# A change to a kernel

A Trainium2 kernel in raw Bass. Each change is traced through the code before it is run; then its result is given, and at the end why.

## The inputs

From the reference program:

~~~python
kernel_name = 'mk_xattn_ffn_d4_seqx_r8_94c0ba'
~~~

The reference program's inputs, by name, type and shape:

~~~text
x: float32 [32, 64, 128]
ctx_1024: float32 [32, 64, 128]
L0_xattn_ln1_g: float32 [128]
L0_xattn_ln1_b: float32 [128]
L0_xattn_ln2_g: float32 [128]
L0_xattn_ln2_b: float32 [128]
L0_xattn_Wq: float32 [128, 1024]
L0_xattn_Wkv: float32 [128, 2048]
L0_xattn_Wo: float32 [1024, 128]
L0_ffn_ln_gamma: float32 [128]
L0_ffn_ln_beta: float32 [128]
L0_ffn_fc1_q: int32 [128, 512]
L0_ffn_fc1_scales: float32 [1, 512]
L0_ffn_fc1_bias: float32 [512]
L0_ffn_fc2_q: int32 [512, 128]
L0_ffn_fc2_scales: float32 [4, 128]
L0_ffn_fc2_bias: float32 [128]
L1_xattn_Wq: float32 [128, 128]
L1_xattn_bq: float32 [128]
L1_xattn_Wk: float32 [128, 128]
L1_xattn_bk: float32 [128]
L1_xattn_Wv: float32 [128, 128]
L1_xattn_bv: float32 [128]
L1_xattn_Wo: float32 [128, 128]
L1_xattn_bo: float32 [128]
L1_ffn_w_r1: float32 [128, 32]
L1_ffn_b_r1: float32 [32]
L1_ffn_w_r2: float32 [32, 8]
L1_ffn_b_r2: float32 [8]
L1_ffn_w_h1: float32 [128, 32]
L1_ffn_b_h1: float32 [32]
L1_ffn_w_h2: float32 [32, 1]
L1_ffn_b_h2: float32 [1]
L1_ffn_expert_w1: float32 [8, 256, 64]
L1_ffn_expert_b1: float32 [8, 64]
L1_ffn_expert_w2: float32 [8, 64, 384]
L1_ffn_expert_b2: float32 [8, 384]
L1_ffn_w_s1: float32 [256, 64]
L1_ffn_b_s1: float32 [64]
L1_ffn_w_s2: float32 [64, 384]
L1_ffn_b_s2: float32 [384]
L1_ffn_shared_weight: float32 []
L1_ffn_w_f1: float32 [128, 256]
L1_ffn_b_f1: float32 [256]
L1_ffn_w_f2: float32 [256, 128]
L1_ffn_b_f2: float32 [128]
L1_ffn_integration_weight: float32 [128]
L1_ffn_mu: float32 [128]
L2_xattn_Wq: float32 [128, 128]
L2_xattn_bq: float32 [128]
L2_xattn_Wk: float32 [128, 128]
L2_xattn_bk: float32 [128]
L2_xattn_Wv: float32 [128, 128]
L2_xattn_bv: float32 [128]
L2_xattn_Wo: float32 [128, 128]
L2_xattn_bo: float32 [128]
L2_ffn_W_in: float32 [128, 512]
L2_ffn_b_in: float32 [512]
L2_ffn_W_out: float32 [512, 128]
L2_ffn_b_out: float32 [128]
L3_xattn_Wq: float32 [128, 128]
L3_xattn_bq: float32 [128]
L3_xattn_Wk: float32 [128, 128]
L3_xattn_bk: float32 [128]
L3_xattn_Wv: float32 [128, 128]
L3_xattn_bv: float32 [128]
L3_xattn_Wo: float32 [128, 128]
L3_xattn_bo: float32 [128]
L3_ffn_gate_w: float32 [8, 128]
L3_ffn_weight: float32 [8, 128, 128]
~~~

## The kernel

This version passes the check below. Parts that the changes do not touch are left out, as marked.

~~~python
from contextlib import ExitStack
import numpy as np
import concourse.bass as bass
from concourse import mybir
F32 = mybir.dt.float32
BF16 = mybir.dt.bfloat16
I32 = mybir.dt.int32
U32 = mybir.dt.uint32
ALU = mybir.AluOpType
ACT = mybir.ActivationFunctionType
AX = mybir.AxisListType
B, S, D = 32, 64, 128
P = 128
TILES = B * S // P
# ... lines 15 to 22 left out
FC = F0 // P
E, HE = 8, 64
EC = E * HE // P
C1 = 512
# ... lines 27 to 57 left out
        self.at, self.banks, self.per_pair = {}, banks or {}, None
    def bank(self, job, t):
        b = self.banks[job]
        return b[t.n] if isinstance(b, dict) else b[t.n % 2]
    def before(self, job, t, more=0):
# ... lines 63 to 68 left out
    at, n = {}, 0
    for name, width in parts:
        at[name] = (n, width)
# ... lines 72 to 80 left out
ROWS, NROWS = pack([("f0_b2", D), ("a1_bo", D), ("a2_bo", D), ("a3_bo", D), ("f2_bo", D),
# ... lines 82 to 87 left out
MASKS = ("A0", "B0", "A1", "B1", "A2", "B2", "AB")
# ... lines 89 to 94 left out
def build(nc, A, out, stop=99):
    banks = Banks()
    ctx = ExitStack()
    with ctx:
        def sb(name, shape, dt=F32):
            return ctx.enter_context(nc.sbuf_tensor(name, shape, dt))
        sems = {}
        def sem(name):
            if name not in sems:
                sems[name] = ctx.enter_context(nc.semaphore(name))
            return sems[name]
# ... lines 106 to 108 left out
        ctx_tok = sb("ctx_tok", [P, TILES * D])
        vecs = sb("vecs", [P, NVECS])
        rows = sb("rows", [P, NROWS])
# ... lines 112 to 120 left out
        def col(table, at, name, i=0, n=1):
            s, _ = at[name]
# ... lines 123 to 131 left out
        def mat(table, at, name):
            s, n = at[name]
            return table[:, s:s + n]
# ... lines 135 to 141 left out
        f0w1 = sb("f0w1", [P, F0])
        f0w2 = sb("f0w2", [P, FC, D])
# ... lines 144 to 150 left out
        f1_lb = sb("f1_lb", [P, 2, 3, C1])
# ... lines 152 to 161 left out
        ARENA = 17 * 1024 + 256
        arena = sb("arena", [P, ARENA])
# ... lines 164 to 176 left out
        def ps(k, n=512, m=0):
            return psum[:, k, m:m + n]
        full = [sem(f"bank_full{k}") for k in range(BANKS)]
        free = [sem(f"bank_free{k}") for k in range(BANKS)]
# ... lines 181 to 185 left out
        def filled(eng, plan, job, t):
            eng.wait_ge(full[plan.bank(job, t)], plan.before(job, t, 1))
        def stored(eng, plan, job, t):
            eng.wait_ge(free[plan.bank(job, t)], plan.before(job, t, 2))
# ... lines 190 to 200 left out
        loaded = {name: sem(f"loaded_{name}") for name, _, _ in LOADS + LATER}
# ... lines 202 to 207 left out
        def sp_load_be2(sp):
# ... lines 209 to 214 left out
            for n in range(2):
                for h in range(2):
                    sp.dma_start(masks[E * n:E * (n + 1), n:6:2, h, :], sel[:, 1 - h:EC - h, h, :]).then_inc(loaded_sel, 16)
                sp.dma_start(masks[E * n:E * (n + 1), 6, n, :], sel[:, n * (EC - 1), n, :]).then_inc(loaded_sel, 16)
# ... lines 219 to 221 left out
        def sp_load_w1f(sp):
            def put(name, src, rows=slice(0, P), a=0, width=None):
                s0, s1 = W1S[name][0], W1F[src][0]
                n = width or W1F[src][1]
                sp.dma_start(w1f[rows, s0 + a:s0 + a + n], A["w1f"][0:rows.stop - rows.start, s1:s1 + n]).then_inc(loaded_w1f, 16)
# ... lines 227 to 230 left out
            for w in range(2):
                sp.dma_start(to[:, w, 0:EC - 1, 0, :], src[:, w, 1:EC, 0, :]).then_inc(loaded_w1f, 16)
                sp.dma_start(to[:, w, EC - 1, 0, :], src[:, w, 0, 0, :]).then_inc(loaded_w1f, 16)
# ... lines 234 to 254 left out
            sp.dma_start(be1[low, 0:EC - 1], A["vecs"][low, b0 + 1:b0 + EC]).then_inc(loaded_w1f, 16)
            sp.dma_start(be1[low, EC - 1:2 * EC - 1], A["vecs"][low, b0:b0 + EC]).then_inc(loaded_w1f, 16)
            sp.dma_start(be1[high, 0:EC], A["vecs"][high, b0:b0 + EC]).then_inc(loaded_w1f, 16)
# ... lines 258 to 263 left out
        consts_ready = sem("consts_ready")
        bqs_ready = sem("bqs_ready")
        f0w_ready = sem("f0w_ready")
        f0_int = sem("f0_int")
        f1_derived_ready = sem("f1_derived_ready")
        sw_tanh = sem("sw_tanh")
        derived_step = sem("derived_step")
        zeroed = sem("zeroed")
        loaded_be2, loaded_sel, loaded_w1f = sem("loaded_be2"), sem("loaded_sel"), sem("loaded_w1f")
        T0 = At(0)
        def pool_setup(pool):
            for k in range(BANKS):
                pool.memset(epsv[:, 0:1] if k % 2 == 0 else epsv[:, 1:2], EPS if k % 2 == 0 else -0.5) \
                    .then_inc(free[k], 1) if k < 2 else pool.sem_inc(free[k], 1)
# ... lines 278 to 297 left out
        def act_setup(act):
            act.preload_act_table(ACT.Exp)
            for c in range(4):
                filled(act, setup_plan, f"A{c}", T0)
                nc.scalar.activation(sclA[:, 8 * (c // 2) + c % 2:8 * (c // 2) + 8:2, :], ps(c).rearrange("p (h d) -> p h d", h=4), ACT.Copy, scale=1.0 / 8.0).then_inc(free[c], 1)
        def act_setup_rest(act):
            nc.scalar.activation(dv("tanh"), vec("shared"), ACT.Tanh, scale=0.5).then_inc(sw_tanh, 1)
            for n, scale in enumerate((D ** -0.5, DH2 ** -0.5, DH2 ** -0.5)):
                nc.scalar.activation(bqs[:, n:n + 1], vec(f"a{n + 1}_bq"), ACT.Copy, scale=scale).then_inc(bqs_ready, 1)
        blank, blank_ready = yln[:, 1, NORMS - 1, :], sem("blank_ready")
# ... lines 308 to 319 left out
        def dve_setup_f0(dve):
            have(dve, "w0q", "rows", "vecs")
            nc.vector.tensor_scalar(hb1[:, :], col(vecs, VECS, "f0_b1", 0, FC), 0.5, None, ALU.mult)
            nc.vector.tensor_copy(f0w1[:, :], w0q[:, 0, :]).then_inc(f0_int, 1)
            nc.vector.tensor_copy(f0w2[:, :, :], w0q[:, 1, :]).then_inc(f0_int, 1)
            nc.vector.tensor_scalar(f0hb[:, :], mat(rows, ROWS, "f0_b2"), 0.5, None, ALU.mult).then_inc(f0_int, 1)
            dve.wait_ge(f0_int, 2)
            nc.vector.scalar_tensor_tensor(out=f0w1[:, :], in0=f0w1[:, :], scalar=-128.0, in1=mat(rows, ROWS, "f0_s1"),
                                           op0=ALU.add, op1=ALU.mult).then_inc(f0w_ready, 1)
            nc.vector.tensor_scalar(f0w2[:, :, :], f0w2[:, :, :], -128.0, 0.25, ALU.add, ALU.mult).then_inc(f0_int, 1)
            dve.wait_ge(f0_int, 4)
            nc.vector.tensor_tensor(f0w2[:, :, :].rearrange("p c d -> p (c d)"), f0w2[:, :, :].rearrange("p c d -> p (c d)"),
                                    mat(rows, ROWS, "f0_s2"), ALU.mult).then_inc(f0w_ready, 1)
        def dve_pieces(i):
            def piece(dve):
# ... lines 335 to 341 left out
                if i == 1:
# ... lines 343 to 349 left out
                    nc.vector.tensor_scalar(dv("sw"), dv("tanh"), 0.5, 0.5, ALU.mult, ALU.add).then_inc(f1_derived_ready, 1)
# ... lines 351 to 364 left out
        class Norm:
            def __init__(self, name, i):
                self.i, self.tiles = i, 0
                self.stats_done, self.var_done, self.eps_added, self.rstd_done, self.y_ready = (
                    sem(f"{name}_{x}") for x in ("stats", "var", "eps", "rstd", "y"))
            def take(self):
                self.tiles += TILES
                return self.tiles - TILES
# ... lines 373 to 395 left out
        def carry(eng, name):
            eng.sem_inc(sem(f"{name}_carried"), 1)
# ... lines 398 to 410 left out
        class Tail:
            def __init__(self, plan, bias, double=False, affine=None, ready=None, job="lnt", norm=None):
# ... lines 413 to 419 left out
                self.bias_added = sem(f"bias_added{self.l}")
# ... lines 421 to 478 left out
            def store(self, act, t):
# ... lines 480 to 487 left out
                if self.ready is not None:
                    stored(act, self.plan, self.job, t)
                    act.sem_inc(self.ready, 1)
# ... lines 491 to 527 left out
        tail_a0 = Tail(a0, ["y", f0hb[:, :]], double=True, affine="f0", ready=sem("a0_lnT_ready"))
        tail_f0 = Tail(a0, [mat(rows, ROWS, "a1_bo")], job="l1", norm=normD)
        tail_a1 = Tail(a0, [], job="l2", norm=normE, ready=sem("a1_lnT_ready"))
# ... lines 531 to 541 left out
        a0_max = sem("a0_max")
        a0_rsum = sem("a0_rsum")
        a0_probs = sem("a0_probs")
        hT0 = carve(FC * P).rearrange("p (c t) -> p c t", c=FC)
        z0 = carve(FC * P).rearrange("p (c t) -> p c t", c=FC)
        f0_silu = sem("f0_silu")
# ... lines 548 to 551 left out
        a1_max, a1_rsum, a1_probs = (sem(f"a1_{x}") for x in ("max", "rsum", "probs"))
        crow = sb("crow", [P, 2, D])
        crow_ready = sem("crow_ready")
# ... lines 555 to 593 left out
        def front_pe(pe, kind, n_tile):
# ... lines 595 to 708 left out
            if kind == "ou":
                u, k = a1_slot(t), a0.bank("ou", t)
                fill(pe, a0, "ou", t)
                stored(pe, a0, "att", t)
                nc.tensor.matmul(ps(k, D), y1[u], wgt(1, "o"), start=True, stop=True).then_inc(full[k], 1)
        def exps(act, t, b):
# ... lines 715 to 717 left out
            for half in range(2):
                k = a0.bank(f"s{b}{'ab'[half]}", t)
                for j in range(4):
                    g = 4 * half + j
                    m = nc.scalar.activation(e0[:, b, g, :], ps(k, P, j * P), ACT.Exp, bias=negmax0[:, b, g:g + 1],
                                             accum_out=sum0[:, b, g:g + 1])
                m.then_inc(free[k], 1)
        def front_act(act, kind, n_tile):
# ... lines 726 to 738 left out
            if kind == "qk":
                u, k = a1_slot(t), a0.bank("qk", t)
                if t.n == 0:
                    act.wait_ge(bqs_ready, 3)
                filled(act, a0, "qk", t)
# ... lines 744 to 747 left out
            if kind == "e1":
# ... lines 749 to 751 left out
                nc.scalar.activation(e1[u], ps(k, P), ACT.Exp, bias=sm1[:, u, 0:1], accum_out=sm1[:, u, 1:2]) \
# ... lines 753 to 755 left out
            if kind == "pt":
                u, k = a1_slot(t), a0.bank("pt", t)
                filled(act, a0, "pt", t)
                nc.scalar.activation(pT1[u], ps(k, P), ACT.Copy).then_inc(free[k], 1)
            if kind == "turn0":
                k = a0.bank("t0a", t)
                filled(act, a0, "t0a", t)
                nc.scalar.activation(pT0[:, 0, 0:4, :], ps(k), ACT.Copy).then_inc(free[k], 1)
            if kind == "key":
                k = a0.bank("key", t)
                filled(act, a0, "key", t)
                nc.scalar.activation(kvk[:, t.n % 2, :, :], ps(k, 2 * P), ACT.Copy).then_inc(free[k], 1)
# ... lines 768 to 776 left out
            if kind == "lnt":
                tail_a0.store(act, t)
            if kind == "u0":
                for half in range(2):
                    k = a0.bank(f"u0{'ab'[half]}", t)
                    filled(act, a0, f"u0{'ab'[half]}", t)
                    nc.scalar.activation(u0T[:, t.n % 2, 8 * half:8 * half + 8, 0 * S:1 * S],
                                         ps(k).rearrange("p (h q) -> p h q", h=8), ACT.Copy).then_inc(free[k], 1)
            if kind == "l1":
                tail_f0.store(act, t)
            if kind == "turn1":
                k = a0.bank("t1a", t)
                filled(act, a0, "t1a", t)
                nc.scalar.activation(pT0[:, 1, 0:4, :], ps(k), ACT.Copy).then_inc(free[k], 1)
            if kind == "l2":
                tail_a1.store(act, t)
            if kind == "u1":
                for half in range(2):
                    k = a0.bank(f"u1{'ab'[half]}", t)
                    filled(act, a0, f"u1{'ab'[half]}", t)
                    nc.scalar.activation(u0T[:, t.n % 2, 8 * half:8 * half + 8, 1 * S:2 * S],
                                         ps(k).rearrange("p (h q) -> p h q", h=8), ACT.Copy).then_inc(free[k], 1)
        def products_act(act):
            for c in range(4):
                filled(act, a0, f"B{c}", T0)
                nc.scalar.activation(prjB[:, 8 * (c // 2) + c % 2:8 * (c // 2) + 8:2, :], ps(4 + c).rearrange("p (h d) -> p h d", h=4), ACT.Copy) \
# ... lines 803 to 823 left out
        def front_dve(dve, kind, n_tile):
            t = At(n_tile)
            if kind == "add2":
                tail_a1.add(dve, t, job="ou")
# ... lines 828 to 848 left out
            if kind == "ctx":
                if t.n == 0:
                    have(dve, "ctx_tok")
                if t.n == EARLY // D:
                    have(dve, "ctx_rest")
                normC.stats(dve, cols(ctx_tok, t), t, 0)
# ... lines 855 to 882 left out
            if kind == "ctx apply":
                normC.apply(dve, cols(ctx_tok, t), t, 0)
                norm02.apply(dve, yln[:, t.n % 2, norm0.i, :], t, 0)
            if kind == "att":
                u, k = a1_slot(t), a0.bank("att", t)
                filled(dve, a0, "att", t)
# ... lines 889 to 929 left out
        def rows_pe(pe):
            fill(pe, a0, "crow", T0)
            have(pe, "wa", "vecs")
            for n in (2, 3):
                m = nc.tensor.matmul(ps(a0.bank("crow", T0), D, (n - 2) * D), vec(f"a{n}_bv").to_broadcast((P, P)), mat(wa, WA, f"a{n}o"), start=True, stop=True)
            m.then_inc(full[a0.bank("crow", T0)], 1)
        def rows_dve(dve):
            filled(dve, a0, "crow", T0)
            have(dve, "rows")
            for n in (2, 3):
                m = nc.vector.tensor_tensor(crow[:, n - 2, :], ps(a0.bank("crow", T0), D, (n - 2) * D), mat(rows, ROWS, f"a{n}_bo"), ALU.add)
                m.then_inc(crow_ready, 1)
            dve.wait_ge(crow_ready, 2)
            dve.sem_inc(free[a0.bank("crow", T0)], 1)
# ... lines 944 to 976 left out
        TC = C1 // P
        N1 = B * S // C1
        SRC = ("s", "A", "B")
        ITER = range(2)
        ALPHA, BETA, GATE = range(3)
        SIDE = {"A": slice(0, HE), "B": slice(HE, P)}
        def turns():
            return [((0, 0), None, 1, None), ((1, 0), (0, 0), None, None), ((0, 1), (1, 0), None, None), ((1, 1), (0, 1), 2, None),
                    ((2, 0), (1, 1), 3, 0), ((3, 0), (2, 0), None, 1), ((2, 1), (3, 0), None, None), ((3, 1), (2, 1), None, None)]
        def pe_turn(new, old, routed, ended):
            def at(kind, arg=None):
                return [(kind, *new, arg)]
            def of(kind):
                return [(kind, *old, None)] if old else []
            first = [] if new[0] or new[1] else [("R", 0, 0, None)]
            order = first + (at("O") if new[1] == 0 and new[0] else []) + at("H", 0) + at("H", 1)
            order += [("L", 0, 0, None)] + at("H", 2) + at("H", 3) + at("H", "s") + [("R", 1, 0, None)] + at("O") if first else []
            if new[1] == 0:
                order += at("M", "A0") + at("M", "B0")
# ... lines 996 to 1003 stand in the diff
            if new[1] == 0:
                order += of("ha") + of("G") + at("W") + at("B", GATE) + at("X", GATE)
            else:
                order += at("B", GATE) + at("X", GATE) + of("ha") + of("G") + at("B", ALPHA) + at("X", ALPHA)
            return order
        def act_turn(new, old, routed, ended):
            def at(kind, arg=None):
                return [(kind, *new, arg)]
# ... lines 1012 to 1019 stand in the diff
                order += of("ha") + at("D") + at("W") + routing + at("C", GATE)
            else:
                order += at("D") + routing + at("C", GATE) + of("ha") + at("C", ALPHA)
            return order
        def dve_turn(new, old, routed, ended):
            def at(kind, arg=None):
                return [(kind, *new, arg)]
            def of(kind):
                return [(kind, *old, None)] if old else []
            first = [] if new[0] or new[1] else [("L", 0, 0, None), ("K", 0, 0, None)]
            order = first
            for m in MASKS:
                order = order + at("M", m)
            if old and old[1] == 0:
                order += of("V")
            order += [("L", 1, 0, None), ("K", 1, 0, None)] if first else []
            order += at("err") + at("clamp") + ([("L", routed, 0, None)] if routed and not first else [])
            routing = [("K", routed, 0, None)] if routed and not first else []
            if new[1] == 0:
# ... lines 1039 to 1043 left out
        def of_last(kind, arg=None):
            return (kind, LAST, 1, arg)
        def of_prev(kind):
            return (kind, PREV, 1, None)
        PE_END = [of_last("B", BETA), of_last("X", BETA), ("lnt0", 0), ("lnt0", 1), of_last("B", GATE), of_last("X", GATE),
                  ("lnt0", 2), ("lnt0", 3), of_last("B", ALPHA), of_last("X", ALPHA), of_prev("ha"), of_prev("G"), ("qk", 0), ("qk", 1),
                  ("s", 0), ("v", 0), of_last("F"), ("v", 1), of_last("ha"), ("s", 1), ("qk", 2), of_last("G"), ("lnt0", 4), of_prev("Z"),
                  ("t", 0), ("qk", 3), of_last("Z")]
        ACT_END = [of_last("C", BETA), ("lnt0", 0), ("lnt0", 1), of_last("D"), ("lnt0", 2), ("lnt0", 3), of_last("C", GATE),
                   of_last("C", ALPHA), of_prev("ha"), ("qk", 0), ("qk", 1), ("v", 0), of_last("F"), ("v", 1), of_last("ha"), ("exp table", 0),
                   ("qk", 2), ("s", 0), ("lnt0", 4), ("t", 0), ("qk", 3), ("s", 1)]
# ... lines 1055 to 1061 left out
        ATT_BANKS = {"s0": 0, "s1": 1, "s2": 2, "s3": 3, "lnt": 4, "v": 6, "ot": 7, "t1": 5, "t0": 4, "out": 7, "av": 6, "qk": 7, "lnt0": 5}
        ATT_PE = [("s", 4), ("lnt", 9), ("v", 5), ("ot", 7), ("t", 5), ("out", 7), ("av", 6), ("qk", 2), ("lnt0", 1)]
        ATT_ACT = [("lnt", 9), ("v", 5), ("ot", 7), ("t", 5), ("qk", 2), ("lnt0", 1), ("s", 4)]
# ... lines 1065 to 1067 left out
        DRAIN_PE = [("lnt", 11), ("K", 0), ("av", 14), ("ot", 13), ("v", 15), ("t", 15), ("out", 13), ("lnt", 12), ("ot", 14), ("av", 15), ("out", 14),
                    ("ot", 15), ("out", 15), ("lnt", 13), ("K", 1), ("lnt", 14), ("V", 0), ("lnt", 15)]
        DRAIN_ACT = [("lnt", 11), ("ot", 13), ("v", 15), ("t", 15), ("ot", 14), ("Kh", 0), ("lnt", 12), ("Kh", 1), ("ot", 15), ("Kh", 2), ("lnt", 13),
                     ("Kh", 3), ("lnt", 14), ("Kh", 4), ("lnt", 15)]
        DRAIN_DVE = [("tail", 12), ("rsum", 14), ("av", 14), ("add", 13), ("stats", 13), ("largest", 0), ("rsum", 15), ("av", 15), ("add", 14),
                     ("stats", 14), ("tail", 13), ("add", 15), ("stats", 15), ("tail", 14), ("largest", 1), ("tail", 15), ("largest", 2)]
        DRAIN_BANKS = {("K", 0): 7, ("av", 14): 1, ("ot", 13): 3, ("out", 13): 3, ("lnt", 12): 0, ("ot", 14): 6, ("out", 14): 6, ("av", 15): 2, ("K", 1): 1,
                       ("ot", 15): 3, ("lnt", 13): 0, ("out", 15): 3, ("V", 0): 5, ("lnt", 14): 0, ("lnt", 15): 0}
        def drained(order, drain):
            rest = [x for x in drain if x[0] not in ("K", "V", "Kh", "largest")]
            at = order.index(rest[0])
            assert sorted(order[at:]) == sorted(rest), (order[at:], rest)
            return order[:at] + drain
        def att_steps(order, done=()):
# ... lines 1082 to 1085 left out
        def att_outputs(kind):
            return {"s": ["s0", "s1", "s2", "s3"], "t": ["t1", "t0"]}.get(kind, [kind])
        def outputs(x):
            kind, c, it, arg = x
            if kind == "H":
                return [f"h{it}{arg}"]
            if kind == "M":
                return [f"m{it}{arg}"]
            if kind == "B":
                return [f"c{it}A{arg}", f"c{it}B{arg}"]
            if kind == "X":
                return [f"c{it}s{p}" for p in shared_parts(it, arg)]
            return {"R": ["rh"], "L": ["lg"], "O": ["oh"], "W": ["cwA", "cwB"], "Z": ["xo"], "F": [f"hh{it}", f"f1{it}0", f"f1{it}1"],
                    "ha": [f"ha{it}"], "G": [f"f2{it}"]}[kind]
        def shared_parts(it, p):
            return {BETA: (BETA, GATE), GATE: (ALPHA,) if it else (), ALPHA: ()}[p]
        def front(kind, n):
            return ("front", kind, n)
        def of_first(kind, arg=None):
            return (kind, 0, 0, arg)
        PE_MIX = [front("qk", 11), front("h", 12), front("as", 11), of_first("R"), front("out", 15), of_first("H", 0), front("lnt", 13),
                  front("fo", 12), of_first("H", 1), front("pt", 11), of_first("L"), of_first("H", 2), front("att", 11), front("h", 13),
                  of_first("H", 3), front("l1", 12), front("ou", 11), of_first("H", "s"), front("l2", 10), front("lnt", 14), ("R", 1, 0, None),
                  front("fo", 13), of_first("O"), front("h", 14), of_first("M", "A0"), of_first("M", "B0"), front("l1", 13),
                  of_first("M", "A1"), of_first("M", "B1"), front("lnt", 15), of_first("M", "A2"), front("l2", 11), of_first("M", "B2"),
                  ("L", 1, 0, None), of_first("M", "AB"), front("fo", 14), front("h", 15), of_first("B", BETA), front("l1", 14),
                  of_first("X", BETA), front("qk", 12), of_first("W"), front("fo", 15), front("as", 12), of_first("B", GATE),
                  of_first("X", GATE), front("l1", 15)]
# ... lines 1114 to 1120 stand in the diff
                   front("att", 11), of_first("K"), front("silu", 13), front("again", 15), front("add2", 11), front("add1", 13),
                   front("again apply", 15), front("apply2", 11), of_first("M", "A0"), front("apply1", 13), of_first("M", "B0"),
                   of_first("M", "A1"), front("silu", 14), of_first("M", "B1"), of_first("M", "A2"), front("add1", 14), of_first("M", "B2"),
                   of_first("M", "AB"), ("L", 1, 0, None), front("apply1", 14), of_first("err"), front("silu", 15), ("K", 1, 0, None),
                   of_first("clamp"), front("as", 12), front("add1", 15), of_first("S"), front("apply1", 15), of_first("U"), front("p", 12),
                   of_first("E")]
        POOL_MIX = [("clear", 0), ("root2", 10), ("bias0", 14), ("root0", 15), ("root1", 12), ("again", 14), ("bias1", 12), ("again", 15),
                    ("bias0", 15), ("root2", 11), ("root1", 13), ("bias1", 13), ("root1", 14), ("bias1", 14), ("root1", 15), ("bias1", 15),
                    ("root2", 12), ("root2", 13), ("root2", 14), ("root2", 15)]
        LATE_TILES = {(1, 0): 13, (0, 1): 14, (1, 1): 15, (2, 0): 16}
        def put(order, new, at):
            out = []
            for x in order:
                out += [x]
                out += [front(kind, n) for after, kind, n in at if (x[:3] == (after[0], *new) and x[3] == after[1]) or after == x]
            return out
        def with_late(order, new, engine):
            n = LATE_TILES.get(new)
            if n is None:
# ... lines 1140 to 1146 stand in the diff
                          (("U", None), "p", n)]}[engine]
            if new == (2, 0):
                moves = {"pe": [(("R", 3, 0, None), ("B", *new, BETA))], "act": [], "dve": []}[engine]
                for x, after in moves:
                    order.remove(x)
                    order.insert(order.index(after) + 1, x)
            order = put(order, new, [x for x in at if x[2] < TILES])
            if engine == "act" and n < TILES:
                order = [("D", *new, n) if x == ("D", *new, None) else x for x in order]
            return order
        def until(order, end):
            return order[:order.index(end[0])] + end
        def whole(turn, mix, end, engine):
            order = mix + [x for at in turns()[1:] for x in with_late(turn(*at), at[0], engine)]
# ... lines 1161 to 1169 left out
        f1, small_jobs = Fills(), []
        turning = pe_order.index(of_prev("ha"))
        for i, x in enumerate(pe_order + a2_pe):
            if x[0] == "front":
# ... lines 1174 to 1181 left out
        f1_V = carve(2 * C1).rearrange("p (n t) -> p n t", n=2)
        f1_H = carve(2 * EC * C1).rearrange("p (n c t) -> p n c t", n=2, c=EC)
        f1_Hm = carve(2 * len(MASKS) * C1).rearrange("p (n k t) -> p n k t", n=2, k=len(MASKS))
        f1_bb = carve(2 * 3 * C1).rearrange("p (n s t) -> p n s t", n=2, s=3)
        f1_Hs = w0[:, 0:2 * C1].rearrange("p (n t) -> p n t", n=2)
        f1_cw = w0[:, 2 * C1:8 * C1].rearrange("p (n s t) -> p n s t", n=2, s=3)
        f1_tg = f1_H[:, :, 0:3, :]
# ... lines 1189 to 1195 left out
        f1_ixf = sb("f1_ixf", [P, 2, TC, 2])
        f1_ends = sb("f1_ends", [P, 2, 2, TC])
        f1_d = sb("f1_d", [P, 2, 2, TC])
        f1_th = sb("f1_th", [P, 2, TC])
        f1_w = sb("f1_w", [P, 2, TC, 2])
        f1_ohT, f1_oh = over(ctx_tok, [C1, TC * 96])
        f1_ohT = f1_ohT[0:96, :].bitcast(BF16).rearrange("p (n t) -> p n t", n=2)
        f1_oh = f1_oh.bitcast(BF16).rearrange("p (n i e) -> p n i e", n=2, i=TC)
# ... lines 1204 to 1211 stand in the diff
        def tiles_ready(eng, tail, t):
            eng.wait_ge(tail.ready, t.times(TC, TC))
        def w1(name, a=0, b=None, rows_=slice(0, P)):
            s0, n = W1S[name]
# ... lines 1216 to 1221 stand in the diff
            X = lnT[:, c * C1:(c + 1) * C1]
            def start(job):
                fill(pe, f1, job, t)
                if job == CLOCK_JOBS.get(kind):
                    keep_clock(pe, f1.bank(job, t), F1_CLOCK.get(x, 0))
                return f1.bank(job, t)
            if kind == "R":
                tiles_ready(pe, tail_a1, t)
# ... lines 1230 to 1237 left out
            if kind == "O":
                k = start("oh")
                pe.wait_ge(f1_onehot[n], nth(c, 1, 1))
# ... lines 1241 to 1248 left out
            if kind == "H":
                if arg == 0 and it:
                    pe.wait_ge(f1_x[n], nth(c, 2, 1))
                    pe.wait_ge(f1_v[n], nth(c, 1, 1))
                k = start(f"h{it}{arg}")
                a, wx, wv = (0, "s1x", "s1v") if arg == "s" else (arg * P, "e1x", "e1v")
                m = nc.tensor.matmul(ps(k), w1(wx, a, a + P), X, start=True, stop=it == 0)
                if it:
# ... lines 1257 to 1263 stand in the diff
            if kind == "B":
                for i, s in enumerate("AB"):
                    k = start(f"c{it}{s}{arg}")
# ... lines 1267 to 1278 stand in the diff
                    k, r = f1.bank(f"c{it}{s}{arg}", t), SIDE[s]
                    nc.tensor.matmul(ps(k), w1("e2", j, j + D, r), f1_Hm[r, n, len(MASKS) - 1, :], start=False, stop=True).then_inc(full[k], 1)
                for s, p in zip("AB", shared_parts(it, arg)):
                    k, r = start(f"c{it}s{p}"), SIDE[s]
                    nc.tensor.matmul(ps(k), w1("s2", p * D, (p + 1) * D, r), f1_Hs[r, n, :], start=True, stop=True).then_inc(full[k], 1)
            if kind == "F":
                k = start(f"hh{it}")
                pe.wait_ge(f1_xnext[n], nth(c, 2, it + 1))
# ... lines 1287 to 1289 left out
                    nc.tensor.matmul(ps(k), w1("f1", j * P, (j + 1) * P), f1_N[n], start=True, stop=True).then_inc(full[k], 1)
            if kind == "ha":
                k, r = start(f"ha{it}"), SIDE["B"]
# ... lines 1293 to 1300 left out
            if kind == "Z":
                k = start("xo")
                pe.wait_ge(f1_x[n], nth(c, 2, 2))
# ... lines 1304 to 1306 left out
        def f1_act(act, x):
            kind, c, it, arg = x
            t, n = At(c), c % 2
            def take(job):
                filled(act, f1, job, t)
                return f1.bank(job, t)
            if kind == "R":
                k = take("rh")
                nc.scalar.activation(f1_rb[:, n, :], psum[0:32, k, :], ACT.Gelu, bias=vec("b_r1")[0:32, :]).then_inc(free[k], 1)
            if kind == "K":
                act.wait_ge(f1_gap[n], nth(c, 1, 1))
                nc.scalar.activation(f1_th[:, n, :], f1_d[:, n, 1, :], ACT.Tanh).then_inc(f1_tanh[n], 1)
# ... lines 1319 to 1324 stand in the diff
                    nc.scalar.activation(f1_cw[:, n, 1 + s, :], ps(k), ACT.Identity, scale=dv("omsw")).then_inc(free[k], 1)
            if kind == "H":
                k = take(f"h{it}{arg}")
                o, b = (f1_Hs[:, n, :], col(v1f, VECS, "b_s1")) if arg == "s" else (f1_H[:, n, arg, :], be1[:, arg:arg + 1])
                nc.scalar.activation(o, ps(k), ACT.Gelu, bias=b).then_inc(free[k], 1)
            if kind == "C":
                jobs = [("A", arg), ("B", arg)] + [("s", p) for p in shared_parts(it, arg)]
                for s, p in jobs:
                    i = SRC.index(s)
                    k = take(f"c{it}{s}{p}")
                    if p == BETA:
                        m = nc.scalar.activation(f1_bb[:, n, i, :], ps(k), ACT.Identity, bias=vec("b_s2", BETA) if s == "s" else 0.0)
                    else:
                        o = f1_tg[:, n, i, :] if p == GATE else f1_ta[n][:, i, :]
                        bias = (dv("hbg") if p == GATE else dv("hba")) if s == "s" else 0.0
                        m = nc.scalar.activation(o, ps(k), ACT.Tanh, bias=bias, scale=0.5)
                    m.then_inc(free[k], 1)
# ... lines 1342 to 1349 stand in the diff
                act.preload_act_table(ACT.Gelu)
            if kind == "F":
                k, r = take(f"hh{it}"), SIDE["B"]
                nc.scalar.activation(f1_bb[r, n, 0, :], psum[r, k, :], ACT.Gelu, bias=col(v1f, VECS, "b_h1")[r, :]).then_inc(free[k], 1)
                for j in range(2):
                    k = take(f"f1{it}{j}")
                    nc.scalar.activation(f1_bb[:, n, 1 + j, :], ps(k), ACT.Gelu, bias=vec("b_f1", j)).then_inc(free[k], 1)
            if kind == "ha":
                k = take(f"ha{it}")
                if it == 0:
                    act.wait_ge(f1_v[n], nth(c, 1, 1))
                nc.scalar.activation(f1_lb[:, n, 0, :], ps(k), ACT.Tanh, bias=dv("hbh2"), scale=0.5).then_inc(free[k], 1)
        def f1_dve(dve, x, chain):
            kind, c, it, arg = x
            t, n = At(c), c % 2
            X = lnT[:, c * C1:(c + 1) * C1]
            tg, ta, lb, cw, bb = f1_tg[:, n, :, :], f1_ta[n], f1_lb[:, n, :, :], f1_cw[:, n, :, :], f1_bb[:, n, :, :]
# ... lines 1367 to 1370 left out
            if kind == "L":
                k = f1.bank("lg", t)
                filled(dve, f1, "lg", t)
                b_r2 = mat(rows, ROWS, "b_r2").unsqueeze(1).to_broadcast((P, TC, E))
# ... lines 1375 to 1390 left out
                nc.vector.scalar_tensor_tensor(out=f1_d[:, n, 1, :], in0=f1_d[:, n, 1, :], scalar=-0.5, in1=f1_d[:, n, 0, :],
                                               op0=ALU.add, op1=ALU.mult).then_inc(f1_gap[n], 1)
                iota = mat(const, CONST, "iota").unsqueeze(1).unsqueeze(1).to_broadcast((P, TC, 3, E))
# ... lines 1394 to 1397 left out
            if kind == "K":
                dve.wait_ge(f1_tanh[n], nth(c, 1, 1))
                w = f1_w[:, n, :, :]
                for s, sign in ((0, -0.5), (1, 0.5)):
                    m = nc.vector.tensor_scalar(w[:, :, s], f1_th[:, n, :], sign, 0.5, ALU.mult, ALU.add)
                link(m)
                for r in range(3):
                    o = f1_oh[:, n, :, 32 * r + 2 * E:32 * r + 2 * E + 2]
                    m = nc.vector.tensor_copy(o, w)
                    if r < 2:
                        link(m)
# ... lines 1409 to 1418 stand in the diff
                else:
                    dve.wait_ge(f1_x[n], nth(c, 2, 1))
                link(nc.vector.tensor_scalar(f1_N[n] if it else f1_V[:, n, :], X, -1.0, vec("mu"), ALU.mult, ALU.add))
            if kind == "clamp":
                for s in SRC:
# ... lines 1424 to 1430 stand in the diff
                    stored(dve, f1, f"c{it}{s}{GATE}", t)
                if it == 0:
                    for s in "AB":
                        stored(dve, f1, f"cw{s}", t)
                link(nc.vector.scalar_tensor_tensor(out=tg, in0=tg, scalar=1.0, in1=cw, op0=ALU.add, op1=ALU.mult))
            if kind == "E":
                o, err = (lb, f1_N[n]) if it else (tg, f1_V[:, n, :])
                link(nc.vector.tensor_tensor(o, tg, lb, ALU.mult))
# ... lines 1439 to 1444 left out
                else:
                    m.then_inc(f1_xnext[n], 1)
            if kind == "V":
# ... lines 1448 to 1450 left out
                nc.vector.tensor_tensor(f1_V[:, n, :], f1_V[:, n, :], ta[:, 0, :], ALU.mult).then_inc(f1_v[n], 1)
            if kind == "P":
                for i, parts in ((slice(0, 1), "s"), (slice(1, 3), "AB")):
# ... lines 1454 to 1459 left out
                nc.vector.scalar_tensor_tensor(out=f1_N[n], in0=ta[:, 0, :], scalar=0.025, in1=f1_N[n], op0=ALU.mult, op1=ALU.add) \
                    .then_inc(f1_xnext[n], 1)
            if kind == "G":
                k = f1.bank(f"f2{it}", t)
                filled(dve, f1, f"f2{it}", t)
                if it == 0:
                    dve.wait_ge(f1_v[n], nth(c, 1, 1))
# ... lines 1467 to 1470 left out
                nc.vector.tensor_tensor(X, X, lb[:, 1, :], ALU.add).then_inc(f1_x[n], 1)
            if kind == "Z":
                k = f1.bank("xo", t)
                filled(dve, f1, "xo", t)
                nc.vector.tensor_tensor(cols(x_tok, t, C1), cols(x_tok, t, C1), ps(k), ALU.add).then_inc(free[k], 1)
# ... lines 1476 to 1481 left out
        def f1_pe_run(pe):
            pe.wait_ge(loaded_w1f, 16 * W1F_LOADS)
            pe.wait_ge(f1_derived_ready, 2)
            for x in pe_order:
                if x[0] == "front":
# ... lines 1487 to 1491 left out
        def f1_act_run(act):
            act.wait_ge(f1_derived_ready, 1)
            act.wait_ge(loaded_w1f, 16 * W1F_LOADS)
            for x in act_order:
                if x[0] == "front":
# ... lines 1497 to 1503 left out
        def f1_dve_run(dve):
            chain = [0]
            nc.vector.memset(f1_oh, 0.0)
            for x in dve_order:
                if x[0] == "front":
# ... lines 1509 to 1513 left out
                if x in (("M", 0, 1, MASKS[-1]), ("M", 1, 1, MASKS[-1])):
                    f2_dve_weights(dve, x[1] == 1)
                if x == ("M", 1, 0, MASKS[-1]):
# ... lines 1517 to 1541 left out
        a_cleared, a_half, a_built = sem("a_cleared"), sem("a_half"), sem("a_built")
        v3 = w0[:, NW3F + 8:NW3F + 8 + B * S]
        km3 = [x.rearrange("p (i b h k) -> p i b h k", i=TC, b=2, h=QUAD) for x in (
            sclA[:, :, :].rearrange("p h d -> p (h d)"), prjB[:, :, :].rearrange("p h d -> p (h d)"), ctx_tok[:, :], w1f[:, 0:B * S])]
        bk3 = sb("bk3", [P, QUAD])
        v3_built = sem("v3_built")
        ahead = {}
        last_tiles = {}
        def form_keys(pe, plan, job, at, c):
            k = plan.bank(job, at)
            fill(pe, plan, job, at)
            nc.tensor.matmul(ps(k), wgt(3, "k"), cT[:, c * C1:(c + 1) * C1], start=True, stop=True).then_inc(full[k], 1)
        def form_values(pe, plan, job, at, c):
            k = plan.bank(job, at)
            fill(pe, plan, job, at)
            for i in range(TC):
                for b in range(2):
                    for r in range(2):
                        w = wgt(3, "v").rearrange("p (g q c) -> p g q c", q=2, c=DH2)[:, :, r, :]
                        x = cT[:, c * C1 + i * P + b * S:c * C1 + i * P + (b + 1) * S]
                        m = nc.tensor.matmul(psum[r * S:(r + 1) * S, k, i * P + b * S:i * P + (b + 1) * S], x, w, start=True, stop=True)
            m.then_inc(full[k], 1)
        def keep_keys(act, c, pieces=range(4)):
            plan, job, at = ahead["K", c]
# ... lines 1566 to 1574 left out
        def keep_values(act, c):
# ... lines 1576 to 1578 left out
            nc.scalar.activation(v3[:, c * C1:(c + 1) * C1], ps(k), ACT.Copy).then_inc(free[k], 1)
        def kept(eng, what, t):
            stored(eng, *ahead[what, t.n // TC])
        def attention(n, before, bias, own=None):
# ... lines 1583 to 1587 left out
            used["n"] = 10 * C1 if late else 21 * C1
# ... lines 1589 to 1597 left out
            assert used["n"] <= (24 * C1 if late else ARENA - (2 * 2 * HALF * 18 + HALF + QUAD)), used
            spread, maxed, exped, inverted = (sem(f"a{n}_{x}") for x in ("spread", "max", "exp", "rsum"))
            def on_pe(pe, kind, n_tile):
# ... lines 1601 to 1604 left out
                if kind == "s":
# ... lines 1606 to 1610 left out
                    stored(pe, a, "qk", t)
                    if n == 3:
                        kept(pe, "K", t)
# ... lines 1614 to 1622 left out
                if kind == "K":
                    form_keys(pe, a, "K", t, t.n)
                if kind == "V":
                    form_values(pe, a, "V", t, t.n)
                if kind == "lnt":
# ... lines 1628 to 1642 left out
                if kind == "t":
                    pe.wait_ge(exped, t.times(1, 1))
# ... lines 1645 to 1670 left out
                if kind == "qk":
                    k = a.bank("qk", t)
                    if t.n == 0:
                        have(pe, "cT")
                    fill(pe, a, "qk", t)
# ... lines 1676 to 1681 left out
            def on_act(act, kind, n_tile):
                t = At(n_tile)
                if kind == "exp table":
                    act.preload_act_table(ACT.Exp)
                if kind == "lnt":
# ... lines 1687 to 1689 left out
                if kind == "v":
# ... lines 1691 to 1701 left out
                    for r in range(2):
                        rows_ = slice(r * S, (r + 1) * S)
                        m = nc.scalar.activation(Vx[rows_, u, :, r * 9:r * 9 + DH2], x[rows_, :].rearrange("p (g c) -> p g c", c=DH2), ACT.Copy)
                    m.then_inc(done, 1)
                if kind == "ot":
                    k = a.bank("ot", t)
                    filled(act, a, "ot", t)
                    nc.scalar.activation(oT2, ps(k, P), ACT.Copy).then_inc(free[k], 1)
                if kind == "t":
                    u = t.n % 2
                    for i in (1, 0):
                        k = a.bank(f"t{i}", t)
                        filled(act, a, f"t{i}", t)
                        nc.scalar.activation(pT2[:, u, 4 * i:4 * i + 4, :], ps(k), ACT.Copy).then_inc(free[k], 1)
# ... lines 1716 to 1725 left out
                if kind == "s":
                    for i in range(4):
                        stored(act, a, f"s{i}", t)
                    nc.scalar.activation(e2[:, t.n % 2, :, :], e2[:, t.n % 2, :, :], ACT.Exp).then_inc(exped, 1)
            def on_dve(dve, kind, n_tile):
# ... lines 1731 to 1745 left out
                if kind == "s":
# ... lines 1747 to 1754 left out
                    for i in range(1, 4):
                        dve.sem_inc(free[i], 1)
# ... lines 1757 to 1799 left out
            def dve_build(dve):
# ... lines 1801 to 1807 left out
                nc.vector.tensor_copy(Vx.rearrange("p u g (r c) -> p (u g) r c", c=9)[:, :, :, DH2],
                                      mat(const, CONST, "half").unsqueeze(1).to_broadcast((P, 4 * HALF, 2))).then_inc(a_built, 2)
# ... lines 1810 to 1886 left out
        f2_step = sem("f2_step")
        f2_wt, f2_xmax, f2_xtop, f2_xq, f2_gelu, f2_wout, f2_hmax, f2_htop, f2_hscale, f2_rounded, f2_hq = (
            sem(f"f2_{x}") for x in ("wt", "xmax", "xtop", "xq", "gelu", "wout", "hmax", "htop", "hscale", "rounded", "hq"))
# ... lines 1890 to 1920 left out
        def f2_dve_first(dve):
            def link(m):
                f2_link(dve, m)
            def top(name, plan, job, done):
# ... lines 1925 to 1928 left out
                dve.sem_inc(free[k], 1)
            def scale_of(name, plan, job):
# ... lines 1931 to 1933 left out
                dve.sem_inc(free[k], 1)
# ... lines 1935 to 1938 left out
            dve.sem_inc(f2_xmax, 1)
# ... lines 1940 to 1960 left out
            dve.sem_inc(f2_hscale, 1)
# ... lines 1962 to 1964 left out
            nc.vector.tensor_copy(v3[:, 3 * C1:4 * C1], ps(k)).then_inc(free[k], 1)
# ... lines 1966 to 1975 left out
        def f2_pe_first(pe):
# ... lines 1977 to 1991 left out
            for i in range(CHUNKS):
                pe.wait_ge(f2_xq, i + 1)
                for c in range(FC):
                    k = f2h.bank(f"h{i}{c}", T0)
                    fill(pe, f2h, f"h{i}{c}", T0)
                    nc.tensor.matmul(ps(k), win2[:, c * P:(c + 1) * P], lnT[:, i * C1:(i + 1) * C1], start=True, stop=True).then_inc(full[k], 1)
# ... lines 1998 to 2002 left out
        def f2_act_first(act):
            k = f2s.bank("wt", T0)
            filled(act, f2s, "wt", T0)
            nc.scalar.activation(win2, ps(k), ACT.Copy).then_inc(free[k], 1)
# ... lines 2007 to 2080 left out
        f3_step, f3_gap, f3_exp, f3_weights, f3_pair, f3_y, f3_chain, f3_added = (
            sem(f"f3_{x}") for x in ("step", "gap", "exp", "weights", "pair", "y", "chain", "added"))
# ... lines 2083 to 2103 left out
        def f3_act(act, kind, n):
            if kind == "f3 exp":
                act.wait_ge(f3_gap, n + 1)
                nc.scalar.activation(ex3[:, slice(*G3[n])], gap3[:, slice(*G3[n])], ACT.Exp).then_inc(f3_exp, 1)
# ... lines 2108 to 2221 left out
        out_stored = sem("out_stored")
# ... lines 2223 to 2232 left out
        def _(sp):
# ... lines 2234 to 2236 left out
        def _(pe):
# ... lines 2238 to 2240 left out
        def _(act):
# ... lines 2242 to 2244 left out
        def _(dve):
# ... lines 2246 to 2248 left out
        def _(pool):
# ... lines 2250 to 2280 left out
def kernel(**i):
# ... lines 2282 to 2284 left out
    x0, a1, f1, a2, a3 = "L0_xattn_", "L1_xattn_", "L1_ffn_", "L2_xattn_", "L3_xattn_"
# ... lines 2286 to 2294 left out
    rows = {"f0_b2": i["L0_ffn_fc2_bias"], "a1_bo": i[a1 + "bo"], "a2_bo": i[a2 + "bo"], "a3_bo": i[a3 + "bo"],
# ... lines 2296 to 2328 left out
~~~

## The check

Each version is built for the chip and then run in the instruction-level simulator with its race detector on. The run must end, and the outputs must be finite and agree with the reference within bounds. A version can fail by a data race, a semaphore race, a deadlock, NaN or inf, wrong values, a read of memory that it has not written, or a refusal by the build. The simulator fills memory that was never written with NaN and refuses most reads of bytes that still belong to an earlier tile.

## Change 1, to the kernel above

~~~diff
--- before.py
+++ after.py
@@ -996,8 +996,7 @@
                 order += (at("H", 2) if not first else []) + at("M", "A1") + (at("H", 3) if not first else []) + at("M", "B1")
                 order += (at("H", "s") if not first else []) + at("M", "A2") + at("M", "B2") + at("M", "AB")
             else:
-                order += at("M", "A0") + at("M", "B0") + at("H", 2) + at("M", "A1") + at("M", "B1") + at("H", 3)
-                order += at("M", "A2") + at("M", "B2") + at("H", "s") + at("M", "AB")
+                order += at("H", 2) + at("H", 3) + at("H", "s")
             order += of("F") + ([("L" if first else "R", routed, 0, None)] if routed else []) + at("B", BETA) + at("X", BETA)
             order += [("L", routed, 0, None)] if routed and not first else []
             order += [("Z", ended, 1, None)] if ended is not None else []
@@ -1012,8 +1011,11 @@
             def of(kind):
                 return [(kind, *old, None)] if old else []
             first = [] if new[0] or new[1] else [("R", 0, 0, None)]
-            order = first + (at("O") if new[1] == 0 and new[0] else []) + at("H", 0) + at("H", 1) + at("H", 2) + at("H", 3) + at("H", "s")
-            order = order[:-2] + [("K", 0, 0, None)] + order[-2:] + [("R", 1, 0, None)] + at("O") + [("K", 1, 0, None)] if first else order
+            if new[1] == 0:
+                order = first + (at("O") if new[0] else []) + at("H", 0) + at("H", 1) + at("M", "A0") + at("M", "B0") + at("H", 2) + at("M", "A1")
+                order += at("H", 3) + at("M", "B1") + at("H", "s") + at("M", "A2") + at("M", "B2") + at("M", "AB")
+            else:
+                order = at("H", 0) + at("H", 1) + at("H", 2) + at("H", 3) + at("H", "s")
             order += of("F") + ([("R", routed, 0, None)] if routed and not first else []) + at("C", BETA)
             routing = [("K", routed, 0, None)] if routed and not first else []
             if new[1] == 0:
@@ -1114,7 +1116,8 @@
         ACT_MIX = [front("qk", 11), front("h", 12), front("lnt", 13), front("e1", 11), ("gelu table", 0), of_first("R"), of_first("H", 0),
                    front("pt", 11), of_first("H", 1), of_first("K"), of_first("H", 2), front("h", 13), of_first("H", 3), front("l1", 12),
                    front("l2", 10), front("lnt", 14), of_first("H", "s"), of_first("O"), ("R", 1, 0, None), front("h", 14), front("l1", 13),
-                   front("lnt", 15), front("l2", 11), front("h", 15), ("K", 1, 0, None), front("l1", 14), of_first("C", BETA), front("qk", 12),
+                   of_first("M", "A0"), of_first("M", "B0"), of_first("M", "A1"), of_first("M", "B1"), front("lnt", 15), of_first("M", "A2"), front("l2", 11),
+                   of_first("M", "B2"), of_first("M", "AB"), front("h", 15), ("K", 1, 0, None), front("l1", 14), of_first("C", BETA), front("qk", 12),
                    of_first("D", 12), of_first("W"), of_first("C", GATE), front("l1", 15)]
         DVE_MIX = [front("add2", 10), front("as", 11), front("silu", 12), front("add0", 15), front("apply2", 10), front("p", 11),
                    front("add1", 12), front("again", 14), front("apply0", 15), front("apply1", 12), of_first("L"), front("again apply", 14),
@@ -1140,7 +1143,7 @@
                 return order
             old = n - 1
             of_old = next((x[1:3] for x in order if x[0] == "F"), (0, 0))
-            at = {"pe": [(("H", 1), "pt", old), (("M", "B0"), "att", old), (("M", "A2"), "ou", old), (("F", *of_old, None) if new[0] == 2 else ("B", BETA), "l2", old),
+            at = {"pe": [(("H", 1), "pt", old), (("H", 2) if new[1] else ("M", "B0"), "att", old), (("H", "s") if new[1] else ("M", "A2"), "ou", old), (("F", *of_old, None) if new[0] == 2 else ("B", BETA), "l2", old),
                          (("X", BETA), "qk", n), (("G", *of_old, None) if new[1] == 0 else ("B", GATE), "as", n)],
                   "act": [(("H", 1), "pt", old), (("F", *of_old, None), "l2", old), (("C", BETA), "qk", n)],
                   "dve": [(("M", "B0"), "att", old), (("M", "A2"), "add2", old), (("M", "AB"), "apply2", old), (("clamp", None), "as", n),
@@ -1204,8 +1207,8 @@
         f1_rb = w0q[0:32, :, :].bitcast(F32)
         def s1(name):
             return [sem(f"f1_{name}{n}") for n in range(2)]
-        f1_gap, f1_tanh, f1_onehot, f1_clamped, f1_exped, f1_log, f1_v, f1_xnext, f1_x = (
-            s1(x) for x in ("gap", "tanh", "onehot", "clamped", "exped", "log", "v", "xnext", "x"))
+        f1_gap, f1_tanh, f1_onehot, f1_clamped, f1_log, f1_v, f1_xnext, f1_x = (
+            s1(x) for x in ("gap", "tanh", "onehot", "clamped", "log", "v", "xnext", "x"))
         f1_chain = sem("f1_chain")
         def nth(c, per, k):
             return c // 2 * per + k
@@ -1216,6 +1219,15 @@
             return w1f[rows_, s0 + a:s0 + (n if b is None else b)]
         CLOCK_JOBS = {"L": "lg", "H": "h0s", "F": "hh1", "Z": "xo"}
         F1_CLOCK = {('L', 0, 0, None): 4, ('H', 2, 0, 's'): 12, ('H', 3, 0, 's'): 8, ('F', 3, 1, None): 5, ('Z', 3, 1, None): 4}
+        f1_masked, f1_kept = sem("f1_masked"), sem("f1_kept")
+        spare = [arena[:, 16384:16896], mat(rows, ROWS, "f0_s1"), mat(rows, ROWS, "f0_s2"), ctx_tok[:, 1792:2048],
+                 f0w1[:, :], f0w2[:, :, :].rearrange("p c d -> p (c d)"), arena[:, 15360:16128]]
+        spare = [x[:, i * C1 // 2:(i + 1) * C1 // 2].bitcast(BF16) for x in spare for i in range(x.shape[1] // (C1 // 2))]
+        f1_mask = [spare[:len(MASKS)], spare[len(MASKS):]]
+        def masked(c, it, arg):
+            return len(MASKS) * [at for at, *_ in turns()].index((c, it)) + MASKS.index(arg) + 1
+        def held(c, arg):
+            return len(MASKS) * c + MASKS.index(arg) + 1
         def f1_pe(pe, x):
             kind, c, it, arg = x
             t, n = At(c), c % 2
@@ -1257,7 +1269,7 @@
                     m = nc.tensor.matmul(ps(k), w1(wv, a, a + P), f1_V[:, n, :], start=False, stop=True)
                 m.then_inc(full[k], 1)
             if kind == "M":
-                if it == 0 and arg == MASKS[0]:
+                if arg == MASKS[0]:
                     stored(pe, f1, "oh", t)
                 k = start(f"m{it}{arg}")
                 nc.tensor.matmul(ps(k), selb[:, MASKS.index(arg), :], f1_ohT[:, n, :], start=True, stop=True).then_inc(full[k], 1)
@@ -1267,12 +1279,12 @@
                     nc.tensor.matmul(ps(k), be2b[:, i, arg * D:(arg + 1) * D], f1_ohT[:, n, :], start=True, stop=False)
                     for j in range(EC - 1):
                         if arg == BETA:
-                            stored(pe, f1, f"m{it}{s}{j}", t)
+                            pe.wait_ge(f1_masked, masked(c, it, f"{s}{j}"))
                         nc.tensor.matmul(ps(k), w1("e2", j * 384 + arg * D, j * 384 + (arg + 1) * D), f1_Hm[:, n, 2 * j + i, :],
                                          start=False, stop=False)
             if kind == "X":
                 if arg == BETA:
-                    stored(pe, f1, f"m{it}AB", t)
+                    pe.wait_ge(f1_masked, masked(c, it, "AB"))
                     stored(pe, f1, f"h{it}s", t)
                 j = 384 * (EC - 1) + arg * D
                 for s in "AB":
@@ -1319,6 +1331,13 @@
             if kind == "O":
                 k = take("oh")
                 nc.scalar.activation(f1_ohT[:, n, :], psum[0:96, k, :].bitcast(BF16)[:, 0:C1], ACT.Copy).then_inc(free[k], 1)
+            if kind == "M":
+                k = take(f"m{it}{arg}")
+                if c >= 2 and arg == MASKS[0]:
+                    act.wait_ge(f1_masked, masked(c - 2, 1, MASKS[-1]))
+                nc.scalar.activation(f1_mask[n][MASKS.index(arg)], ps(k), ACT.Copy).then_inc(free[k], 1)
+                stored(act, f1, f"m{it}{arg}", t)
+                act.sem_inc(f1_kept, 1)
             if kind == "W":
                 for s, job in enumerate(("cwA", "cwB")):
                     k = take(job)
@@ -1342,8 +1361,8 @@
             if kind == "D":
                 act.preload_act_table_set("natural_log_exp_and_others")
                 act.wait_ge(f1_clamped[n], nth(c, 2, it + 1))
-                nc.scalar.activation(f1_lb[:, n, :, :], f1_lb[:, n, :, :], ACT.Exp).then_inc(f1_exped[n], 1)
-                act.wait_ge(f1_exped[n], nth(c, 2, it + 1))
+                nc.scalar.activation(f1_lb[:, n, :, :], f1_lb[:, n, :, :], ACT.Exp).then_inc(f1_log[n], 1)
+                act.wait_ge(f1_log[n], nth(c, 4, 2 * it + 1))
                 nc.scalar.activation(f1_lb[:, n, :, :], f1_lb[:, n, :, :], ACT.Ln, bias=1.0).then_inc(f1_log[n], 1)
                 if arg is not None:
                     front_act(act, "e1", arg)
@@ -1409,10 +1428,11 @@
                         link(nc.vector.tensor_tensor(w, w, o, ALU.subtract))
                 m.then_inc(f1_onehot[n], 1)
             if kind == "M":
-                k, j = f1.bank(f"m{it}{arg}", t), EC - 1 if arg == "AB" else int(arg[1])
+                i, j = MASKS.index(arg), EC - 1 if arg == "AB" else int(arg[1])
                 stored(dve, f1, f"h{it}{j}", t)
-                filled(dve, f1, f"m{it}{arg}", t)
-                nc.vector.tensor_tensor(f1_Hm[:, n, MASKS.index(arg), :], f1_H[:, n, j, :], ps(k), ALU.mult).then_inc(free[k], 1)
+                if it == 0:
+                    dve.wait_ge(f1_kept, held(c, arg))
+                nc.vector.tensor_tensor(f1_Hm[:, n, i, :], f1_H[:, n, j, :], f1_mask[n][i], ALU.mult).then_inc(f1_masked, 1)
             if kind == "err":
                 if it == 0:
                     tiles_ready(dve, tail_a1, t)
@@ -1424,7 +1444,7 @@
                     stored(dve, f1, f"c{it}{s}{BETA}", t)
                 nc.vector.tensor_scalar(lb, bb, 40.0, None, ALU.min).then_inc(f1_clamped[n], 1)
             if kind == "S":
-                dve.wait_ge(f1_log[n], nth(c, 2, it + 1))
+                dve.wait_ge(f1_log[n], nth(c, 4, 2 * it + 2))
                 link(nc.vector.tensor_tensor(lb, bb, lb, ALU.max))
             if kind == "U":
                 for s in SRC:
~~~

### Trace

Step 1. Hunks in order.
- pe_turn: the `it == 1` turn drops the seven M items and keeps H 2, H 3, H "s".
- act_turn: `it == 0` turns gain seven M items between and after the H items; the special line for the first turn goes.
- ACT_MIX: seven `of_first("M", ...)` are added after `front("l1", 13)`.
- with_late: PE's anchors for "att" and "ou" become H 2 and H "s" when `new[1]` is 1.
- Semaphores: f1_exped goes. f1_masked, f1_kept, the `spare`/`f1_mask` views and masked()/held() arrive.
- f1_pe: M waits for "oh" at any `it`; B and X wait on f1_masked instead of the bank's free.
- f1_act: new M copies the PSUM mask to bf16 SBUF, waits for its own copy and increments f1_kept; D now uses f1_log for both Exp and Ln.
- f1_dve: M multiplies f1_H by the SBUF mask, waits on f1_kept when it == 0 and increments f1_masked; S waits for `nth(c, 4, 2 * it + 2)`.

Step 2. Does the turn index match the DVE order? turns() gives (0,0),(1,0),(0,1),(1,1),(2,0),(3,0),(2,1),(3,1). DVE performs seven M per turn in MASKS order, one increment each. masked(0,0,"A0") = 1, masked(0,0,"AB") = 7, masked(1,1,"A0") = 22, masked(3,1,"AB") = 56. DVE_MIX holds A0, B0, A1, B1, A2, B2, AB once each. The counts agree.

Step 3. f1_kept: ACT does seven per c, for c = 0, 1, 2, 3, so held(0,"A0") = 1 and held(3,"AB") = 28. ACT_MIX lists them in MASKS order, as does act_turn. With it == 1 the DVE makes no wait, but its own it == 0 wait on the same mask came earlier on that queue. The count is sound; whether it is reachable is taken up in step 7.

Step 4. f1_log: for c = 0, Exp brings 1, the wait is `nth(0,4,1)` = 1, Ln brings 2, and S waits for 2. At it = 1 these are 3, 3, 4, 4. For c = 2, it = 0 they are 5, 5, 6, 6. Ln and Exp run in place on f1_lb, and the Exp is waited for, so the same-engine read-after-write is ordered. Other users of f1_exped or f1_log in omitted lines cannot be judged.

Step 5. Mask storage. The bias add into f0w1 pairs it with f0_s1, so that row has width F0; f0_s2 likewise. C1 // 2 = 256 fp32 words hold 512 bf16. If F0 is 512 (its line is left out), the pieces are 2+2+2+1+2+2+3 = 14, seven per parity. The copy has SBUF bf16 as output and PSUM fp32 as input, legal for ScalarE. The multiply now has two SBUF inputs starting at partition 0, also legal.
Lifetimes: f0_s1 and f0_s2 are read in dve_setup_f0, before f0w_ready, long before tile 13. f0w1 and f0w2 serve c = 1, after PE's `front("h", 15)` and `front("fo", 15)`; matmuls complete in order, so the full that ACT awaits covers them. The f1_oh view of ctx_tok ends at 512 + 384 = 896, below 1792. Arena offsets 15360 and 16384 lie beyond 1024 + 4096 + 7168 + 3072 = 15360 if carving starts at 0; the reset of carve is left out.

Step 6. Reuse: ACT for c = 2 waits masked(0,1,"AB") = 21, the last read of parity 0 by c = 0. For c = 3 it waits masked(1,1,"AB") = 28. Both are DVE turns before the one being prepared, so they do not wait on the new masks.

Step 7. Can the added M waits in the mixed first turn be met? The three orders around tile 13 are:
- PE_MIX: `of_first("O")`, h 14, M A0, M B0, `front("l1", 13)`, M A1, M B1, lnt 15, ...
- ACT_MIX: O, R 1, h 14, `front("l1", 13)`, M A0, M B0, ...
- DVE_MIX: "again apply" 15, apply2 11, M A0, `front("apply1", 13)`, M B0, ...
DVE at M A0 (c = 0, it = 0) executes `dve.wait_ge(f1_kept, held(c, arg))`, that is f1_kept >= 1. The only increment is `act.sem_inc(f1_kept, 1)` in ACT's M, and the first is M A0.

Step 8. What stands before ACT's M A0? `front("l1", 13)` calls `tail_f0.store(act, t)`, which stores the "l1" bank and so needs PE's l1 fill of tile 13. That PE item is a transpose of the normalised row of tail_f0. Who produces the row? The Norm class has y_ready; `front("add2")` calls `tail_a1.add(..., job="ou")`, and tail_a1 has job "l2", so suffix 2 belongs to l2. Suffix 1 belongs to tail_f0 and l1: fo 13, add1 13, root1 13, apply1 13, l1 13. The ends of the mixes fit the pairing: DVE has apply1 15 after add1 15, and PE has l1 15 last. The body of the l1 branch in front_pe is left out, but a transpose of tile 13 cannot precede its apply.

Step 9. Chain by queue order:
 - DVE M A0 waits for f1_kept = 1.
 - ACT M A0 stands behind ACT l1 13.
 - ACT l1 13 waits for PE l1 13.
 - PE l1 13 waits for DVE apply1 13.
 - DVE apply1 13 stands behind DVE M A0.
That is a closed cycle. Before the change DVE's M A0 waited only for PE's mask fill, which precedes l1 13 on PE, so no cycle existed. Could apply1 13 run ahead? The Trainium skill's page "TensorE: Matmul & The Clock Gate" states that ACT and DVE are strict FIFO, and a wait holds the DVE queue. Nothing lets it pass.

Step 10. Later turns, briefly. In turn (1,0), ACT has all M before `l2`, which follows F; DVE's apply2 follows M AB. No such inversion there. PE's "att" at H 2 in it == 1 turns keeps its order with ACT's pt at H 1. D and S are not reached by the cycle's point.

Step 11. Weighing. The counts, mask reuse and f1_log values hold on the printed lines. Storage overlaps stay open on omitted lines, but none would be met before the stall on a certain schedule. The cycle through f1_kept, l1 13 and apply1 13 occurs on every schedule. The forecast is that the simulator stops with DVE waiting for f1_kept, ACT for the l1 bank and PE for the normalised tile 13.

Verdict before the run: it deadlocks (chance of passing: 7 in 100).

### Result

The version deadlocked.

~~~text
DeadlockException: Deadlock detected!
simulate(): machine quiescent with 14 timeline(s) still parked — deadlock:
  Core 0: ACT waits for PE, PE waits for DVE, DVE waits for ACT.
  Core 0: ACT is stuck at I-7036 (Activation, kernel.py:486): bank_full3 (Sem103) is 36 and must be >= 37. PE I-2617 (Matmult, kernel.py:478) would add 1, but PE is stuck at it; 70 more instructions would add to it.
  Core 0: PE is stuck at I-2617 (Matmult, kernel.py:478): normd_y (Sem178) is 13 and must be >= 14. DVE I-9972 (TensorScalarPtr, kernel.py:394) would add 1, but comes 2 instructions after I-9969, where DVE is stuck; 2 more instructions would add to it.
  Core 0: DVE is stuck at I-9969 (TensorTensor, kernel.py:1435): f1_kept (Sem215) is 0 and must be >= 1. ACT I-7040 (EventSemaphore, just before kernel.py:1338) would add 1, but comes 2 instructions after I-7036, where ACT is stuck; 27 mo
~~~

## Trying a fix

Step 9 found this cycle. ACT I-7036 is l1 13 (bank_full3 36, needs 37); PE I-2617 is its transpose (normd_y 13, needs 14); DVE I-9969 is M A0 (f1_kept 0, needs 1). ACT_MIX must put its copies before l1 13, as PE_MIX does.

~~~diff
--- before.py
+++ after.py
@@ -1116,6 +1116,6 @@
         ACT_MIX = [front("qk", 11), front("h", 12), front("lnt", 13), front("e1", 11), ("gelu table", 0), of_first("R"), of_first("H", 0),
                    front("pt", 11), of_first("H", 1), of_first("K"), of_first("H", 2), front("h", 13), of_first("H", 3), front("l1", 12),
-                   front("l2", 10), front("lnt", 14), of_first("H", "s"), of_first("O"), ("R", 1, 0, None), front("h", 14), front("l1", 13),
-                   of_first("M", "A0"), of_first("M", "B0"), of_first("M", "A1"), of_first("M", "B1"), front("lnt", 15), of_first("M", "A2"), front("l2", 11),
+                   front("l2", 10), front("lnt", 14), of_first("H", "s"), of_first("O"), ("R", 1, 0, None), front("h", 14), of_first("M", "A0"),
+                   of_first("M", "B0"), front("l1", 13), of_first("M", "A1"), of_first("M", "B1"), front("lnt", 15), of_first("M", "A2"), front("l2", 11),
                    of_first("M", "B2"), of_first("M", "AB"), front("h", 15), ("K", 1, 0, None), front("l1", 14), of_first("C", BETA), front("qk", 12),
                    of_first("D", 12), of_first("W"), of_first("C", GATE), front("l1", 15)]
~~~

PE fills M A0 and M B0 before l1 13, so ACT can copy both without apply1 13. DVE then passes M A0 and reaches apply1 13, which releases l1 13. The seven increments and their order stay the same. The later mixed items show no such inversion. The remaining risk is a hidden overlap of the mask storage with left-out arena users, or a race there. Chance of passing: 70 in 100.

The patched version passed the check.

The run confirms that the cycle is gone and the version ends with right values; it was not run on a chip. The patch cures the fault, keeps every part of the change and adds no wait. "ACT_MIX must put its copies before l1 13, as PE_MIX does" is too wide: PE_MIX has only M A0 and M B0 there, and by the printed orders M A0 alone there would break this cycle (not run). Calling I-2617 a transpose, and the doubt about mask storage, rest on left-out lines.

## Why change 1 failed

On in-order queues, a wait is met only if nothing ahead of the signalling item needs work queued behind the waiter. The rule is in the code's waits and queue orders. Before the change, DVE's first mask product needed PE's mask fill and ACT's store of H 0, both ahead of l1 13 on their queues. The Trainium skill's "TensorE: Matmul & The Clock Gate" calls ACT and DVE strict FIFO, so a chip would hang too (not run).

The trace in hindsight. The forecast was right. Step 9 decided it, on the orders set out in steps 7 and 8.

Step 9 has one false phrase: "DVE's M A0 waited only for PE's mask fill". The earlier code also had `stored(dve, f1, f"h{it}{j}", t)`, an ACT store of H 0. That store stands ahead of l1 13 in `ACT_MIX`, so the absence of the old cycle still holds.

Step 8 inferred the l1 and apply1 pairing from names, with the l1 branch left out; the message bears it out. Step 5 also misnames an operation: the instruction on `f0w1` adds the constant -128 and then multiplies by `f0_s1`, so it is no bias add; the width drawn from it is unaffected. Step 5 assumed F0 = 512, a carve start of 0 and which items use f0w1 and f0w2. The deadlock does not settle the storage doubts. The patched version's pass shows only that its check found no fault there.

To carry over. When a consumer's wait moves from one engine's signal to a new step on another in-order engine, list what stands before that new step in its hand-written order, and check that none of it needs work queued behind the consumer.
